# A change to a kernel

A Trainium2 kernel in raw Bass. Each change is traced through the code before it is run; then its result is given, and at the end why.

## The inputs

The reference program's inputs, by name, type and shape:

~~~text
L0_attn_x: float32 [2, 1024, 512]
L0_attn_Wqkv: float32 [512, 384]
L0_attn_bqkv: float32 [384]
L0_attn_Wo: float32 [128, 512]
L0_attn_bo: float32 [512]
L0_ffn_gate_qweight: int32 [64, 1376]
L0_ffn_gate_scales: float32 [4, 1376]
L0_ffn_gate_qzeros: int32 [4, 172]
L0_ffn_gate_g_idx: int32 [512]
L0_ffn_up_qweight: int32 [64, 1376]
L0_ffn_up_scales: float32 [4, 1376]
L0_ffn_up_qzeros: int32 [4, 172]
L0_ffn_up_g_idx: int32 [512]
L0_ffn_down_qweight: int32 [172, 512]
L0_ffn_down_scales: float32 [10, 512]
L0_ffn_down_qzeros: int32 [10, 64]
L0_ffn_down_g_idx: int32 [1376]
~~~

## The kernel

This version passes the check below. Parts that the changes do not touch are left out, as marked.

~~~python
from contextlib import ExitStack
import numpy as np
import concourse.bass as bass
from concourse import mybir
F32 = mybir.dt.float32
F32R = mybir.dt.float32r
BF16 = mybir.dt.bfloat16
I32 = mybir.dt.int32
ALU = mybir.AluOpType
ACT = mybir.ActivationFunctionType
AX_X = mybir.AxisListType.X
P = 128
TOKENS, HID, INTER = 2048, 512, 1376
# ... lines 14 to 16 left out
KT = HID // P
NT = -(-INTER // P)
GK, GD = HID // GROUP, INTER // GROUP
HEAD = HID // 4
# ... lines 21 to 29 left out
UNITS = 3 * NT
QSLOTS = 6
# ... lines 32 to 45 left out
def width(i):
    return min(P, INTER - i * P)
def macaron(nc, x, w_qkv, b_qkv, w_o, b_o, packed, scales, zeros, g_idx, ident, shifts, groups, out):
    ctx = ExitStack()
    with ctx:
# ... lines 51 to 53 left out
        def place(name, shape, dtype, offset=None):
            t = nc.alloc_sbuf_tensor_at(name, shape, dtype, offset=at[0] if offset is None else offset)
            if offset is None:
                at[0] += -(-size_of(shape, dtype) // 32) * 32
            return t
        def placer(first, end):
            here = [first]
            def over(name, shape, dtype):
                t = place(name, shape, dtype, here[0])
# ... lines 63 to 66 left out
        wd = place("wd", [P, NT, 2, HID], F32R)
        blk_at = at[0]
        blk = place("blk", [P, 7, 2, 2, ROWS], F32R)
        ring_at = at[0]
        ring = place("ring", [P, 2, 7, 2, 2, P], F32R)
        h2_at = at[0]
        h2_back = place("h2", [P, NT, ROWS], F32)
        hT_at = at[0]
        hT = place("hT", [P, 3, 2, ROWS], F32R)
        tmp_at = at[0]
        p1s = place("p1s", [P, 2, ROWS], F32)
        u2 = place("u2", [P, 2, ROWS], F32)
        g1 = place("g1", [P, 2, ROWS], F32)
        u3 = place("u3", [P, 2, ROWS], F32)
        tmp_end = at[0]
        xn_at = at[0]
        xn = place("xn", [P, 2, RT, HID], F32)
        xres_at = at[0]
        xres = place("xres", [P, RT, HID], F32)
        scratch_end = at[0]
        idt = place("idt", [P, P], F32)
        shift = place("shift", [P, 1], I32)
        grp = place("grp", [P, 4], F32)
        bqkv = place("bqkv", [P, 3], F32)
        stats = place("stats", [P, 2, RT, 6], F32)
        mv = place("mv", [P, 2, RT, 2], F32)
        rstd = place("rstd", [P, 2, RT], F32)
        nmr = place("nmr", [P, 2, RT], F32)
        mhalf = place("mhalf", [P, RT], F32)
        spare = place("spare", [P, 1], F32)
        mx = place("mx", [P, QT], F32)
        nmx = place("nmx", [P, QT], F32)
        sums = place("sums", [P, QT], F32)
        rinv = place("rinv", [P, QT], F32)
        t24_at = at[0]
        t24 = place("t24", [P, 2, 2, P], F32)
        t13_at = at[0]
        tab_d = place("tab_d", [P, HID], BF16)
        oh_d = place("oh_d", [P, D_COLS], BF16)
        assert at[0] <= nc.sbuf_usable_end, at[0]
        blk_f = place("blk_f", [P, 7, 2, 2, ROWS], F32, blk_at)
        wp = place("wp", [P, NT - 1, 4, 2, 2, P], F32R, blk_at)
        wp_last = place("wp_last", [P, 4, 2, 2, INTER - (NT - 1) * P], F32R, blk_at + (NT - 1) * 8 * HID * 2)
        assert blk_at + (NT - 1) * 8 * HID * 2 + 16 * (INTER - (NT - 1) * P) * 4 <= h2_at + ROWS * 4
        over_h2 = placer(h2_at + ROWS * 4, hT_at)
        xn0 = over_h2("xn0", [P, 2, RT, HID], F32)
# ... lines 113 to 118 stand in the diff
        over_xres = placer(xres_at, scratch_end)
        wf = over_xres("wf", [P, 2, HID], F32)
        hs = over_xres("hs", [P, 2, ROWS], F32)
        wi = place("wi", [P, HID], BF16, t24_at)
        t13 = place("t13", [P, 2, 2, P], F32, t13_at)
        over_wp = placer(blk_at + 7 * 8 * HID * 2, h2_at)
        idx = over_wp("idx", [P, HID + D_COLS], I32)
        idf = over_wp("idf", [P, HID + D_COLS], F32)
        def scratch(name, shape, dtype):
            return over_wp(name, shape, dtype)
        SC = GK * INTER // P
        ZP = 16
        ZC = GK * INTER // PACK // ZP
        SP_D, SC_D = 8 * GD, HID // 8
        ZP_D, ZC_D = 4 * GD, HID // PACK // 4
        cuts = []
        for kind, n_p, n_c, z_p, z_c in (("gu", P, 2 * SC, 2 * ZP, ZC), ("d", SP_D, SC_D, ZP_D, ZC_D)):
            cuts.append((
                scratch(f"sc_{kind}", [P, n_c], F32)[0:n_p, :],
                scratch(f"rest_{kind}", [P, n_c], F32)[0:n_p, :],
                scratch(f"rest2_{kind}", [P, n_c], F32)[0:n_p, :],
                scratch(f"parts_{kind}", [P, 3, n_c], BF16)[0:n_p, :, :],
                scratch(f"zq_{kind}", [P, z_c], I32)[0:z_p, :],
                scratch(f"zi_{kind}", [P, z_c, PACK], I32)[0:z_p, :, :],
                scratch(f"zb_{kind}", [P, z_c, PACK], BF16)[0:z_p, :, :]))
# ... lines 144 to 148 left out
        bo = place("bo", [P, HID], F32, blk_at + (S4 * 4 + 1) * ROWS * 4)
# ... lines 150 to 153 left out
        wo = over_ring("wo", [P, 2, HID], F32R)
# ... lines 155 to 158 left out
        osb = over_tmp("osb", [P, 2, HID], F32)
        oT = over_tmp("oT", [P, 2, 2, 2 * P], F32R)
        over_ring = placer(ring_at, h2_at)
        wq_raw = over_ring("wq_raw", [P, KT, 3 * HEAD], F32)
        wo_raw = over_ring("wo_raw", [P, HID], F32)
        ps = ctx.enter_context(nc.psum_tensor("ps", [P, 8, 512], F32))
        LOW = (0, 4, 4, 0)
        Z_BANK, S_BANK = 2, 3
        def product_bank(q, which):
            return LOW[q] + which
        def plain_bank(half, i, m):
            return 2 * (i % 2) + m if half else 4 + m if i == 0 else m
        def down_bank(q, half, r):
            if q == 0 and half:
                return (3, 2, 0, 1)[r]
            return 4 - LOW[q] + r if half == 0 else LOW[q] + (r - 1) % 4
        def turn_at(q, what, kt):
            if q == 2:
                return {A11: (2, 3), A12: (0, 1), A21: (5, 6), A22: (7, 5)}[what][kt]
            return LOW[q] + (A11, A21, A22, A12).index(what)
        TURN_BANK = (2, 3, 0, 1)
        PT_BANK, PV_BANK, OUT_BANK = 2, 0, 1
# ... lines 181 to 186 stand in the diff
        d_small, d_grp, d_cut_gu, d_cut_d, d_idx_gu, d_idx_d, d_bqkv, d_wq, d_wo, d_bo = (
# ... lines 188 to 193 stand in the diff
        d_row = [None] + [sem(f"d_row{t}") for t in range(1, 12)]
        d_res = [sem(f"d_res{n}") for n in range(RT)]
        d_st = [sem(f"d_st{n}") for n in range(RT)]
        s_gate, s_up, s_sz, s_P1, s_P2, s_P6, s_P7, s_P4, s_P3, s_rows, s_down, s_turn = (
            sem(n) for n in ("s_gate", "s_up", "s_sz", "s_P1", "s_P2", "s_P6", "s_P7", "s_P4", "s_P3", "s_rows", "s_down", "s_turn"))
        s_qkv, s_vturn, s_score, s_pturn, s_pv, s_proj = (
            sem(n) for n in ("s_qkv", "s_vturn", "s_score", "s_pturn", "s_pv", "s_proj"))
        s_silu, s_rhi, s_whi, s_th13, s_th24, s_p1, s_g1, s_g2, s_hhi, s_x21, s_xhi, s_shi = (
            sem(n) for n in ("s_silu", "s_rhi", "s_whi", "s_th13", "s_th24", "s_p1", "s_g1", "s_g2", "s_hhi", "s_x21", "s_xhi", "s_shi"))
        s_ahi, s_qhi, s_qkvhi, s_exp, s_phi, s_ohi, s_out = (
            sem(n) for n in ("s_ahi", "s_qhi", "s_qkvhi", "s_exp", "s_phi", "s_ohi", "s_out"))
        s_unp, s_int, s_wf, s_tab, s_oh, s_h, s_rlo, s_t13, s_tlo13 = (
            sem(n) for n in ("s_unp", "s_int", "s_wf", "s_tab", "s_oh", "s_h", "s_rlo", "s_t13", "s_tlo13"))
        s_u2, s_u3, s_c22, s_c21, s_u1, s_h1, s_hlo, s_sum, s_bn, s_var, s_nmr, s_half, s_xsum, s_xlo, s_slo34 = (
            sem(n) for n in ("s_u2", "s_u3", "s_c22", "s_c21", "s_u1", "s_h1", "s_hlo", "s_sum", "s_bn", "s_var", "s_nmr", "s_half",
                             "s_xsum", "s_xlo", "s_slo34"))
        s_alo, s_qkvlo, s_max, s_nmx, s_plo, s_olo, s_rinv, s_last = (
            sem(n) for n in ("s_alo", "s_qkvlo", "s_max", "s_nmx", "s_plo", "s_olo", "s_rinv", "s_last"))
        s_cst, s_cut, s_ohd, s_rstd, s_wlo, s_t24, s_tlo24, s_h2, s_slo12, s_qlo, s_xb, s_att = (
            sem(n) for n in ("s_cst", "s_cut", "s_ohd", "s_rstd", "s_wlo", "s_t24", "s_tlo24", "s_h2", "s_slo12", "s_qlo", "s_xb", "s_att"))
        s_ln = [sem(f"s_ln{t}") for t in range(12)]
        def f32(ap):
            return ap.bitcast(F32)
# ... lines 217 to 230 left out
        def summed_lo(q, what, kt):
            mine = [s for s in (LOW_TILES if q % 2 else LOW_HALVES) if (s[0] in (S1, S2)) == (what in (S1, S2))]
            return 4 * (q - 1) + mine.index((what, kt)) + 1
        PLAIN_USES = tuple((half, i) for half in range(2) for i in range(NT))
        USES = tuple((0, i) for i in range(NT - 1)) + ((1, 0), (1, 1), (0, NT - 1)) + tuple((1, i) for i in range(2, NT))
        def use(q, half, i):
            return len(USES) * q + (USES if q else PLAIN_USES).index((half, i))
        def unit(u):
            return u % 3, u // 3
        def unit_view(u, flat):
            m, i = unit(u)
            if m == 2:
                return flat[0:width(i), :]
            return flat.rearrange("p (b k c) -> p b k c", b=2, k=2)[:, :, :, 0:width(i)]
        def plain(i):
            return wp_last[:, :, :, :, :] if i == NT - 1 else wp[:, i, :, :, :, :]
        def unit_weights(u, half):
            m, i = unit(u)
            return wd[0:width(i), i, half, :] if m == 2 else plain(i)[:, 2 * m:2 * m + 2, half, :, :]
        q_count = [0] * QSLOTS
        q_ready = []
        for n in range(UNITS):
# ... lines 253 to 258 stand in the diff
            return t[:, :, :, 0:width(i)]
        def ordinal(q, i):
            return NT * (q - 1) + i
        def slot_of(n):
            return (n + 1) % 2
        B_KEPT, ALL_KEPT = 32, 48
        def row_tiles(dram, first):
            return dram[first:first + ROWS, :].rearrange("(r p) c -> p r c", p=P)
        def flat(ap, n_cols):
            return ap.rearrange("g n -> (g n)").rearrange("(p c) -> p c", c=n_cols)
        def spread(indices):
            return indices.rearrange("(o n) -> o n", o=1).to_broadcast([FOLD, indices.shape[0]])
        def table(eng, m, at_row=0):
            if m == 2:
                (_, _, _, parts, _, _, zb), dst, g, done = cuts[1], tab_d, GD, d_tab[3 if at_row else 2]
            else:
                (_, _, _, parts, _, _, zb), dst, g, done, at_row = cuts[0], tab_gu, GK, d_tab[m], FOLD * m
                parts, zb = parts[:, :, m * SC:(m + 1) * SC], zb[m * ZP:(m + 1) * ZP, :, :]
            for j in range(3):
                eng.dma_start(dst[at_row + j * g:at_row + (j + 1) * g, :], parts[:, j, :]).then_inc(done, 16)
            row = at_row + Z_ROW
            eng.dma_start(dst[row:row + g, :], zb.rearrange("p c j -> p (c j)")).then_inc(done, 16)
        def maker(eng, semaphore):
# ... lines 282 to 295 left out
        def unpack_zeros(eng, step, sc, rest, rest2, parts, zq, zi, zb):
            step(*(lambda j=j: eng.tensor_scalar(zi[:, :, j], zq, BITS * j, 15, ALU.logical_shift_right, ALU.bitwise_and)
                   for j in range(PACK)))
            step(lambda: eng.tensor_scalar(zb.rearrange("p c j -> p (c j)"), zi.rearrange("p c j -> p (c j)"),
                                           1.0, None, ALU.add))
# ... lines 301 to 304 left out
        def one_hot(eng, step, cols, which, dst):
            step(lambda: eng.scalar_tensor_tensor(out=dst, in0=idf[:, cols], scalar=grp[:, which:which + 1], in1=dst,
                                                  op0=ALU.is_equal, op1=ALU.add))
        GU_COLS, DOWN_COLS = slice(0, HID), slice(HID, HID + D_COLS)
# ... lines 309 to 314 left out
        def _(sp):
# ... lines 316 to 329 left out
            def load_units(units):
                for u in units:
                    if u >= UNITS:
                        return
                    m, i = unit(u)
                    s = u % QSLOTS
                    if u >= QSLOTS:
                        sp.wait_ge(s_int, u - QSLOTS + 1)
                    for k in range(1 if m == 2 else KT):
                        if m == 2:
                            rows = packed[2][i * 16:i * 16 + width(i) // PACK, :]
                            dst = qs[:, s, :, :].rearrange("p k c -> p (k c)")[0:width(i), :]
                        else:
                            rows = packed[m][k * 16:(k + 1) * 16, i * P:i * P + width(i)]
                            dst = qs[:, s, k, 0:width(i)]
                        n_rows, n_cols = rows.shape
                        src = rows.rearrange("r (o c) -> r o c", o=1).to_broadcast([n_rows, PACK, n_cols])
                        sp.dma_start(dst, src).then_inc(d_q[s], 16)
            def kept(i, parts):
                side = wsaved[i].rearrange("p a (h c) -> p a h c", c=P)[:, parts, :, 0:width(i)]
                return side.rearrange("p a h c -> p (a h c)") if width(i) == P else side.rearrange("p a h c -> p (a h) c")
            def as_kept(i, chip):
                chip = f32(chip)
                return chip.rearrange("p a h k c -> p (a h k c)" if width(i) == P else "p a h k c -> p (a h k) c")
            def save_plain(i):
# ... lines 355 to 360 stand in the diff
                sp.wait_ge(s_tlo24, j + 1)
                sp.dma_start(kept(i, slice(P5, P3)), as_kept(i, t_blocks(i))).then_inc(d_kept[i], 16)
            def load_block(n):
                i = n % NT
                if n < NT:
                    sp.wait_ge(d_kept[i], ALL_KEPT)
                for part, parts in enumerate((slice(0, 4), slice(4, 7))):
                    if n == NT + 2 and part == 0:
                        sp.wait_ge(s_P7, n - 1)
                    elif n >= 2 and n not in (NT, NT + 1):
                        sp.wait_ge((s_P2, s_P3)[part], n - 1)
                    chip = ring[:, slot_of(n), parts, :, :, 0:width(i)]
                    sp.dma_start(as_kept(i, chip), kept(i, parts)).then_inc(d_ring[slot_of(n)][part], 16)
            (sc_gu, _, _, _, zq_gu, _, _), _ = cuts
            for m in range(2):
                sp.dma_start(sc_gu[:, m * SC:(m + 1) * SC], flat(scales[m], SC)).then_inc(d_cut_gu, 16)
            for m in range(2):
                sp.dma_start(zq_gu[m * ZP:(m + 1) * ZP, :], flat(zeros[m], ZC)).then_inc(d_cut_gu, 16)
            sp.dma_start(grp[:, :], groups).then_inc(d_grp, 16)
            sp.dma_start(idt[:, :], ident).then_inc(d_small, 16)
            sp.dma_start(shift[:, :], shifts).then_inc(d_small, 16)
            load_units([0])
            sp.wait_ge(s_cut, CUT_STEPS)
            sp.wait_ge(s_tab, ZERO_STEPS)
            table(sp, 1)
            load_units([1, 2])
            sp.wait_ge(s_cut, 2 * CUT_STEPS)
            sp.wait_ge(s_tab, 2 * ZERO_STEPS)
            table(sp, 2)
            load_units([3, 4, 5])
            load_rows(1, x, ROWS)
            load_units([6, 7])
            table(sp, 2, FOLD)
# ... lines 394 to 399 stand in the diff
            load_rows(2, x, 2 * ROWS)
# ... lines 401 to 411 stand in the diff
                sp.wait_ge(d_kept[i], ALL_KEPT)
            load_block(0)
            load_block(1)
            store_rows(1, stream, ROWS)
            def finish_pair(q, src, dst):
                k = 2 * q + (4 if q >= 2 else 0)
                first = (q % 2) * SEQ
                store_rows(2 * q, dst, first)
                load_residual(k + 1, src, first + ROWS)
                store_rows(2 * q + 1, dst, first + ROWS)
            load_residual(2, x, SEQ)
            for n in range(NT - 2):
                if n == 0:
                    sp.wait_ge(s_turn, turned(1, A12, 1))
                    stored(0)
                    load_rows(4, stream, 0)
                    stored(1)
                    load_rows(5, stream, ROWS)
                load_block(n + 2)
            sp.wait_ge(s_P3, NT - 1)
            sp.dma_start(wq_raw[:, :, :], w_qkv.rearrange("(k p) c -> p k c", p=P)).then_inc(d_wq, 16)
            sp.dma_start(wo_raw[:, :], w_o).then_inc(d_wo, 16)
            sp.wait_ge(s_P3, NT)
            sp.dma_start(bo[:, :], b_o.rearrange("(o n) -> o n", o=1).to_broadcast([P, HID])).then_inc(d_bo, 16)
# ... lines 436 to 491 left out
        def _(pe):
            def product(q, which, bank, slot, i, onto=False):
                w = width(i)
# ... lines 495 to 516 left out
            def down(q, half, i):
                e = use(q, half, i)
                w = width(i)
# ... lines 520 to 527 left out
                mm.then_inc(s_down, 1)
# ... lines 529 to 537 left out
            def plain_product(half, i, m, kts=range(KT), by_tile=False):
                w, x_of = width(i), (xT0, xT1)[half]
                for k in kts:
                    if by_tile:
                        pe.wait_ge(s_rlo, k + 1)
                    mm = passes(ps[0:w, plain_bank(half, i, m), :], lambda h: plain(i)[:, 2 * m + k // 2, h, k % 2, :],
# ... lines 544 to 546 left out
            def scales_zeros(u):
                if u >= UNITS:
                    return
                m, i = unit(u)
                w = width(i)
                if u:
# ... lines 553 to 556 left out
                    pe.wait_ge(s_wf, u)
# ... lines 558 to 568 left out
            def plain_top():
# ... lines 570 to 598 left out
                pe.wait_ge(s_wf, UNITS)
# ... lines 600 to 603 left out
                pe.wait_ge(s_wlo, UNITS)
# ... lines 605 to 871 left out
            pair(2, 1)
            bottom(2)
            pair(3)
            bottom(3)
        @block.scalar
        def _(act):
            def copy(dst, src):
                return act.activation(dst, src, ACT.Copy)
            def ln_apply(t, tiles=range(RT)):
                act.wait_ge(s_nmr, {0: 1, 2: 2, 3: 3}[t])
                for r in tiles:
                    act.activation(x_rows(t)[:, r, :], x_rows(t)[:, r, :], ACT.Identity, bias=nmr[:, t % 2, r:r + 1],
                                   scale=rstd[:, t % 2, r:r + 1]).then_inc(s_ln[t], 1)
            def rows_hi(t):
                for k in range(KT):
                    act.wait_ge(s_turn, KT * t + k + 1)
                    bank = TURN_BANK[k] if t else 4 + k
                    copy((xT0, xT1)[t][:, 0, k, :], ps[:, bank, :]).then_inc(s_rhi, 1)
            def w_hi(u):
                if u >= UNITS:
                    return
                act.wait_ge(s_wf, u + 1)
# ... lines 894 to 905 stand in the diff
                act.wait_ge(s_h, e + 1)
                if e >= 3:
                    act.wait_ge(s_down, e - 2)
                copy(hT[0:w, e % 3, 0, :], hidden(i)[0:w, :] if half else hs[0:w, i % 2, :]).then_inc(s_hhi, 1)
            def plain_top():
                w_hi(1)
                for i in range(NT):
                    w = width(i)
                    act.wait_ge(s_gate, i + 1)
                    if i >= 2:
                        act.wait_ge(s_hlo, i - 1)
                    act.activation(hs[0:w, i % 2, :], ps[0:w, plain_bank(0, i, 0), :], ACT.Silu).then_inc(s_silu, 1)
                    for u in (2, 3) if i == 0 else (3 * i + 3,):
                        w_hi(u)
                    plain_hi(0, i)
                    w_hi(3 * i + 4)
                    w_hi(3 * i + 5)
            def plain_bottom():
                for i in range(NT):
                    w = width(i)
                    if i == NT - 1:
                        act.wait_ge(s_up, 2 * NT)
                    act.wait_ge(s_gate, NT + i + 1)
                    if i == NT - 4:
                        act.wait_ge(d_kept[NT - 1], ALL_KEPT)
                    act.activation(hidden(i)[0:w, :], ps[0:w, plain_bank(1, i, 0), :], ACT.Silu).then_inc(s_silu, 1)
                    if i:
# ... lines 933 to 940 stand in the diff
                copy(blk_f[:, S3, 1, kt, :], ps[:, turn_at(q, A21, kt), :]).then_inc(s_x21, 1)
            def x_hi(q, what, kt):
                act.wait_ge(s_turn, turned(q, what, kt))
                copy(blk[:, what, 0, kt, :], ps[:, turn_at(q, what, kt), :]).then_inc(s_xhi, 1)
            def sum_hi(q, what, kt):
                act.wait_ge(s_xsum, summed(q, what, kt))
                if q == 2 and what == S4 and kt == 1:
                    act.wait_ge(s_xb, 2 * QT)
                copy(blk[:, what, 0, kt, :], blk_f[:, what, 1, kt, :]).then_inc(s_shi, 1)
            def first_out(n):
                act.wait_ge(s_P1, n + 1)
                if n >= 2:
                    act.wait_ge(s_c21, n - 1)
                w = width(n % NT)
                copy(p1s[0:w, n % 2, :], ps[0:w, product_bank(n // NT + 1, 0), :]).then_inc(s_p1, 1)
            def silu_top(n):
                act.wait_ge(s_P2, n + 1)
                if n >= 2:
                    act.wait_ge(s_h1, n - 1)
                if n == NT:
                    act.wait_ge(s_att, 2 * QT - 2)
                w = width(n % NT)
                act.activation(g1[0:w, n % 2, :], ps[0:w, product_bank(n // NT + 1, 0), :], ACT.Silu).then_inc(s_g1, 1)
            def silu_bottom(n):
                i = n % NT
                act.wait_ge(s_c21, n + 1)
                act.activation(hidden(i)[0:width(i), :], hidden(i)[0:width(i), :], ACT.Silu).then_inc(s_g2, 1)
            def top_hi(q, i):
                e, n, w = use(q, 0, i), ordinal(q, i), width(i)
                act.wait_ge(s_h1, n + 1)
                if e >= 3:
                    act.wait_ge(s_down, e - 2)
                copy(hT[0:w, e % 3, 0, :], u2[0:w, n % 2, :]).then_inc(s_hhi, 1)
            def bottom_hi(q, i):
                if q == 0:
                    plain_hi(1, i)
                    return
                e, w = use(q, 1, i), width(i)
                act.wait_ge(s_h2, ordinal(q, i) + 1)
                act.wait_ge(s_down, e - 2)
# ... lines 981 to 1142 left out
        def _(dve):
            def minus(dst, a, b):
                return dve.tensor_tensor(out=dst, in0=a, in1=b, op=ALU.subtract)
            def plus(dst, a, b):
                return dve.tensor_tensor(out=dst, in0=a, in1=b, op=ALU.add)
# ... lines 1148 to 1154 left out
            def ln_var(t):
# ... lines 1156 to 1161 left out
                dve.tensor_scalar(rstd[:, t % 2, :], mv[:, t % 2, :, 1], EPS, None, ALU.add).then_inc(s_var, 1)
# ... lines 1163 to 1171 left out
            def x_sum(q, what, kt):
# ... lines 1173 to 1177 left out
                if what == S1:
                    dve.wait_ge(s_x21, copied(q, kt))
                    plus(dst, turned_tile(A22), a21).then_inc(s_xsum, 1)
                elif what == S3:
                    dve.wait_ge(s_xsum, summed(q, S1, kt))
                    minus(dst, turned_tile(A11), a21).then_inc(s_xsum, 1)
                elif what == S2:
                    dve.wait_ge(s_xsum, summed(q, S1, kt))
                    minus(dst, blk_f[:, S1, 1, kt, :], turned_tile(A11)).then_inc(s_xsum, 1)
                else:
                    dve.wait_ge(s_xsum, summed(q, S2, kt))
                    minus(dst, turned_tile(A12), blk_f[:, S2, 1, kt, :]).then_inc(s_xsum, 1)
            def x_sum_split(what, kt):
# ... lines 1191 to 1195 left out
                if what == S2:
                    dve.wait_ge(s_xsum, summed(2, S1, kt))
                    minus(dst, blk_f[:, S1, 1, kt, :], high).then_inc(s_half, 1)
                    dve.wait_ge(s_half, half)
                    minus(dst, dst, low).then_inc(s_xsum, 1)
                elif what == S4:
                    dve.wait_ge(s_xsum, summed(2, S2, kt))
                    minus(dst, high, blk_f[:, S2, 1, kt, :]).then_inc(s_half, 1)
                    dve.wait_ge(s_half, half)
                    plus(dst, dst, low).then_inc(s_xsum, 1)
                else:
                    dve.wait_ge(s_xsum, summed(2, S1, kt))
                    minus(dst, high, dst).then_inc(s_half, 1)
                    dve.wait_ge(s_half, half)
                    plus(dst, dst, low).then_inc(s_xsum, 1)
            def x_lo(q, what, kt):
                dve.wait_ge(s_xhi, split(q, what, kt))
                minus(blk[:, what, 1, kt, :], ps[:, turn_at(q, what, kt), :], f32(blk[:, what, 0, kt, :])).then_inc(s_xlo, 1)
            def sum_lo(q, what, kt):
                dve.wait_ge(s_shi, summed(q, what, kt))
                minus(blk[:, what, 1, kt, :], blk_f[:, what, 1, kt, :], f32(blk[:, what, 0, kt, :])).then_inc(s_slo34, 1)
            def rows_lo(t):
                dst = (xT0, xT1)[t]
                for k in range(KT):
                    bank = TURN_BANK[k] if t else 4 + k
                    dve.wait_ge(s_rhi, KT * t + k + 1)
                    minus(dst[:, 1, k, :], ps[:, bank, :], f32(dst[:, 0, k, :])).then_inc(s_rlo, 1)
            def unpack(u):
                if u >= UNITS:
                    return
                s = u % QSLOTS
                dve.wait_ge(d_q[s], q_ready[u])
                flat = unit_view(u, qs[:, s, :, :].rearrange("p k c -> p (k c)"))
                dve.tensor_scalar(flat, flat, shift[0:flat.shape[0], 0:1], 15, ALU.logical_shift_right,
                                  ALU.bitwise_and).then_inc(s_unp, 1)
            def dequantise(u, unpack_next=True):
                if u >= UNITS:
                    return
                flat = unit_view(u, qs[:, u % QSLOTS, :, :].rearrange("p k c -> p (k c)"))
                dve.wait_ge(s_unp, u + 1)
                dve.wait_ge(s_sz, u + 1)
                minus(unit_view(u, wi[:, :]), flat, unit_view(u, ps[:, Z_BANK, :])).then_inc(s_int, 1)
# ... lines 1238 to 1243 stand in the diff
                    unpack(u + 1)
            def plain_lo(half, i):
                e, w = use(0, half, i), width(i)
                dve.wait_ge(s_hhi, e + 1)
                minus(hT[0:w, e % 3, 1, :], hidden(i)[0:w, :] if half else hs[0:w, i % 2, :], f32(hT[0:w, e % 3, 0, :]))\
                    .then_inc(s_hlo, 1)
            def plain_top():
                dequantise(1)
                dve.wait_ge(s_ohd, 2)
                one_hot(dve, hots, DOWN_COLS, 1, oh_d[:, :])
                for i in range(NT):
                    w = width(i)
                    for u in (2, 3, 4) if i == 0 else (3 * i + 3,):
                        dequantise(u)
                    dve.wait_ge(s_up, i + 1)
                    dve.wait_ge(s_silu, i + 1)
                    dve.tensor_tensor(out=hs[0:w, i % 2, :], in0=hs[0:w, i % 2, :], in1=ps[0:w, plain_bank(0, i, 1), :],
                                      op=ALU.mult).then_inc(s_h, 1)
                    if i:
                        dequantise(3 * i + 4)
                    if i == 2:
                        ln_stats(1)
                    if i == 4:
                        ln_var(1)
                    if i == 6:
                        ln_apply(1)
# ... lines 1270 to 1285 stand in the diff
                dve.wait_ge(s_th13, j + 1)
                minus(t_blocks(i)[:, 0:4:2, 1, :, :], t, f32(t_blocks(i))[:, 0:4:2, 0, :, :]).then_inc(s_tlo13, 1)
            def plain_bottom():
                for i in range(NT):
                    w = width(i)
                    dve.wait_ge(s_up, NT + i + 1)
                    dve.wait_ge(s_silu, NT + i + 1)
                    dve.tensor_tensor(out=hidden(i)[0:w, :], in0=hidden(i)[0:w, :], in1=ps[0:w, plain_bank(1, i, 1), :],
                                      op=ALU.mult).then_inc(s_h, 1)
                    if i:
                        first_blocks_lo(i - 1)
                    first_blocks(i)
                    if i in (1, 2, 4, 5):
                        ln_stats(2 if i < 3 else 3, (0, 1) if i in (1, 4) else (2, 3))
                    if i in (2, 5):
# ... lines 1301 to 1308 stand in the diff
                dve.wait_ge(s_p1, n + 1)
                dve.wait_ge(s_P6, n + 1)
                plus(u2[0:w, n % 2, :], ps[0:w, product_bank(n // NT + 1, 1), :], p1s[0:w, n % 2, :]).then_inc(s_u2, 1)
            def up_bottom(n):
                w, q = width(n % NT), n // NT + 1
                if n >= 2:
                    dve.wait_ge(s_h2, n - 1)
                dve.wait_ge(s_P7, n + 1)
                plus(u3[0:w, n % 2, :], ps[0:w, product_bank(q, 1), :], p1s[0:w, n % 2, :]).then_inc(s_u3, 1)
                dve.wait_ge(s_u3, n + 1)
                plus(u3[0:w, n % 2, :], ps[0:w, product_bank(q, 2), :], u3[0:w, n % 2, :]).then_inc(s_c22, 1)
            def gate_bottom(n):
                i = n % NT
                w = width(i)
                dve.wait_ge(s_P4, n + 1)
                plus(hidden(i)[0:w, :], ps[0:w, product_bank(n // NT + 1, 1), :], p1s[0:w, n % 2, :]).then_inc(s_c21, 1)
            def up_top(n):
                w = width(n % NT)
                dve.wait_ge(s_P3, n + 1)
                plus(u2[0:w, n % 2, :], ps[0:w, product_bank(n // NT + 1, 2), :], u2[0:w, n % 2, :]).then_inc(s_u1, 1)
                dve.wait_ge(s_u1, n + 1)
                dve.wait_ge(s_g1, n + 1)
                dve.tensor_tensor(out=u2[0:w, n % 2, :], in0=u2[0:w, n % 2, :], in1=g1[0:w, n % 2, :], op=ALU.mult)\
                    .then_inc(s_h1, 1)
            def top_lo(q, i):
                e, n, w = use(q, 0, i), ordinal(q, i), width(i)
                dve.wait_ge(s_hhi, e + 1)
                minus(hT[0:w, e % 3, 1, :], u2[0:w, n % 2, :], f32(hT[0:w, e % 3, 0, :])).then_inc(s_hlo, 1)
            def bottom_lo(q, i):
                if q == 0:
                    plain_lo(1, i)
                    return
                e, w = use(q, 1, i), width(i)
                dve.wait_ge(s_hhi, e + 1)
                minus(hT[0:w, e % 3, 1, :], hidden(i)[0:w, :], f32(hT[0:w, e % 3, 0, :])).then_inc(s_hlo, 1)
            def residual(q, half):
                g = 2 * q + half
                k = g + (4 if q >= 2 else 0)
                for r in range(RT):
                    if r < RT - 1:
                        dve.wait_ge(s_rows, (RT - 1) * g + r + 1)
                    else:
                        dve.wait_ge(s_down, use(q, half, NT - 1) + 1)
                    dve.wait_ge(d_res[r], 16 * (k + 1))
                    dve.scalar_tensor_tensor(out=xres[:, r, :], in0=ps[:, down_bank(q, half, r), :], scalar=0.5, in1=xres[:, r, :],
                                             op0=ALU.mult, op1=ALU.add).then_inc(s_sum, 1)
# ... lines 1355 to 1395 left out
            def t_lo(a, kts):
                dst = x_turned(a)
                for k in kts:
                    dve.wait_ge(s_ahi, KT * a + k + 1)
                    minus(dst[:, 1, k, :], ps[:, TURN_BANK[k], :], f32(dst[:, 0, k, :])).then_inc(s_alo, 1)
# ... lines 1401 to 1433 left out
            def p_lo(b, j):
                m, g = QT * b + j, j // 2
                for half in range(2):
                    dve.wait_ge(s_phi, 2 * m + half + 1)
                    at_ = (slice(4 * half, 4 * half + 4), slice((j % 2) * P, (j % 2 + 1) * P))
                    minus(pT[:, g % 2, 1, at_[0], at_[1]], ps[:, PT_BANK + half, :].rearrange("p (k c) -> p k c", k=4),
# ... lines 1440 to 1443 left out
            def total(b, j):
# ... lines 1445 to 1448 left out
                dve.scalar_tensor_tensor(out=xres[:, j % RT, :], in0=ps[:, out_bank(b, j), :], scalar=rinv[:, j:j + 1],
                                         in1=xres[:, j % RT, :], op0=ALU.mult, op1=ALU.add).then_inc(s_last, 1)
            def qk_lo(a, j, dst):
# ... lines 1452 to 1454 left out
                dve.scalar_tensor_tensor(out=dst[:, 1, cols], in0=ps[:, (Q_BANK, K_BANK)[j][half], :], scalar=bqkv[:, j:j + 1],
                                         in1=f32(dst[:, 0, cols]), op0=ALU.add, op1=ALU.subtract).then_inc(s_qkvlo, 1)
            def v_lo(a):
# ... lines 1458 to 1460 left out
                minus(v[:, 1, rows_, :].rearrange("p c d -> p (c d)"), ps[:, VT_BANK[half], :],
                      f32(v[:, 0, rows_, :]).rearrange("p c d -> p (c d)")).then_inc(s_qkvlo, 1)
            def heads_out(b, g):
                dve.wait_ge(s_ohi, 4 * b + g + 1)
                minus(oT[:, g % 2, 1, :], ps[:, PV_BANK, 0:2 * P], f32(oT[:, g % 2, 0, :])).then_inc(s_olo, 1)
# ... lines 1466 to 1525 left out
                    sum_lo(2, what, kt)
            up_bottom(NT)
            gate_bottom(NT)
            up_top(NT)
            top_lo(2, 0)
            pair(2, 1)
            bottom(2)
            pair(3)
            bottom(3)
        @block.gpsimd
        def _(pool):
            def minus(dst, a, b):
                return pool.tensor_tensor(out=dst, in0=a, in1=b, op=ALU.subtract)
            def deviation(t):
                pool.wait_ge(s_var, 2 * (t + 1))
                pool.tensor_tensor(out=rstd[:, t % 2, :], in0=rstd[:, t % 2, :], in1=mhalf[:, :], op=ALU.pow).then_inc(s_rstd, 1)
            def ln_apply(t, tiles=range(RT)):
                pool.wait_ge(s_rstd, t + 1)
                for r in tiles:
                    pool.tensor_scalar(x_rows(t)[:, r, :], x_rows(t)[:, r, :], mv[:, t % 2, r, 0:1], rstd[:, t % 2, r:r + 1],
                                       ALU.subtract, ALU.mult).then_inc(s_ln[t], 1)
            def w_lo(u):
                pool.wait_ge(s_whi, u + 1)
# ... lines 1549 to 1565 stand in the diff
                pool.wait_ge(s_shi, summed(q, what, kt))
                pool.wait_ge(s_xsum, summed(q, S2 if what == S1 else S4, kt))
                minus(blk[:, what, 1, kt, :], blk_f[:, what, 1, kt, :], f32(blk[:, what, 0, kt, :])).then_inc(s_slo12, 1)
            def hidden_bottom(n):
                i = n % NT
                w = width(i)
                pool.wait_ge(s_g2, n + 1)
                pool.wait_ge(s_c22, n + 1)
                pool.tensor_tensor(out=hidden(i)[0:w, :], in0=hidden(i)[0:w, :], in1=u3[0:w, n % 2, :], op=ALU.mult).then_inc(s_h2, 1)
            def pair(q):
                t = {1: 4, 2: 10}.get(q)
                for i in range(NT):
                    if t and i in (4, 7):
                        deviation(t + (i == 7))
                        ln_apply(t + (i == 7))
                    hidden_bottom(ordinal(q, i))
            def bottom(q):
                for kt in range(2):
                    for what in (S1, S2):
                        sum_lo(q + 1, what, kt)
            _, (sc_d, _, _, _, zq_d, _, _) = cuts
            pool.dma_start(sc_d, flat(scales[2], SC_D)).then_inc(d_cut_d, 16)
# ... lines 1588 to 1603 left out
            for u in range(UNITS):
# ... lines 1605 to 1613 left out
            for k in range(KT):
                pool.wait_ge(s_qhi, k + 1)
                minus(wq[:, 1, k, :], wq_raw[:, k, :], f32(wq[:, 0, k, :])).then_inc(s_qlo, 1)
            pool.wait_ge(s_qhi, KT + 1)
            minus(wo[:, 1, :], wo_raw[:, :], f32(wo[:, 0, :])).then_inc(s_qlo, 1)
            pool.wait_ge(d_bo, 16)
            def add_bias(b, tiles):
                for j in tiles:
                    r = j % RT
                    pool.wait_ge(d_res[r], 16 * (5 + 2 * b + j // RT))
                    pool.tensor_tensor(out=xres[:, r, :], in0=xres[:, r, :], in1=bo[:, :], op=ALU.add).then_inc(s_xb, 1)
            def total(b, j):
                pool.wait_ge(s_out, QT * b + j + 1)
                pool.tensor_tensor(out=xres[:, j % RT, :], in0=xres[:, j % RT, :], in1=osb[:, j % 2, :], op=ALU.add)\
# ... lines 1628 to 1649 left out
def kernel(**inputs):
# ... lines 1651 to 1654 left out
    def take(name, a):
        a = np.ascontiguousarray(a)
        arrays[name] = a
        return nc.dram_tensor(name, a.shape, mybir.dt.from_np(a.dtype), kind="ExternalInput").ap()
# ... lines 1659 to 1664 left out
    out = nc.dram_tensor("out_0", (TOKENS, HID), F32, kind="ExternalOutput").ap()
# ... lines 1666 to 1672 left out
~~~

## The check

Each version is built for the chip and then run in the instruction-level simulator with its race detector on. The run must end, and the outputs must be finite and agree with the reference within bounds. A version can fail by a data race, a semaphore race, a deadlock, NaN or inf, wrong values, a read of memory that it has not written, or a refusal by the build. The simulator fills memory that was never written with NaN and refuses most reads of bytes that still belong to an earlier tile.

## Change 1, to the kernel above

~~~diff
--- before.py
+++ after.py
@@ -113,6 +113,7 @@
         tab_gu = over_h2("tab_gu", [P, INTER], BF16)
         oh_gu = over_h2("oh_gu", [P, HID], BF16)
         t_last = place("t_last", [P, 4, 2, 2, INTER - (NT - 1) * P], F32R, h2_at + ROWS * 4)
+        full = place("full", [P, 2, 4, 2, P], F32, hT_at)
         xT0 = place("xT0", [P, 2, KT, ROWS], F32R, xn_at)
         xT1 = place("xT1", [P, 2, KT, ROWS], F32R, tmp_at)
         qs = place("qs", [P, QSLOTS, KT, P], I32, tmp_at)
@@ -181,6 +182,7 @@
         Q_BANK, K_BANK, V_BANK, VT_BANK = (5, 1), (6, 4), (4, 0), (7, 0)
         QKV_ORDER = ((2, 0, 1), (1, 2, 0))
         wsaved = nc.dram_tensor("wsaved", [NT, P, 7, 4 * P], F32, kind="Internal").ap()
+        wfull = nc.dram_tensor("wfull", [NT, P, 2, HID], F32, kind="Internal").ap()
         stream = nc.dram_tensor("stream", [2 * TOKENS, HID], F32, kind="Internal").ap()
         def sem(name):
             return ctx.enter_context(nc.semaphore(name))
@@ -188,6 +190,8 @@
             sem(n) for n in ("d_small", "d_grp", "d_cut_gu", "d_cut_d", "d_idx_gu", "d_idx_d", "d_bqkv", "d_wq", "d_wo", "d_bo"))
         d_q = [sem(f"d_q{n}") for n in range(QSLOTS)]
         d_tab = [sem(f"d_tab{n}") for n in range(4)]
+        d_full = [sem(f"d_full{n}") for n in range(2)]
+        d_back = [sem(f"d_back{n}") for n in range(2)]
         d_kept = [sem(f"d_kept{n}") for n in range(NT)]
         d_ring = [[sem(f"d_ring{n}{part}") for part in range(2)] for n in range(2)]
         d_x0 = [sem(f"d_x0{n}") for n in range(RT)]
@@ -253,6 +257,12 @@
             q_count[n % QSLOTS] += 16 * (1 if n % 3 == 2 else KT)
             q_ready.append(q_count[n % QSLOTS])
         T_ORDER = (NT - 1,) + tuple(range(NT - 1))
+        def full_slot(j):
+            return 1 - j % 2
+        def full_blocks(j):
+            return full[:, full_slot(j), :, :, 0:width(T_ORDER[j])]
+        def full_saves(u):
+            return 16 * len([v for v in range(u % 2, u, 2) if v % 3 < 2])
         def t_blocks(i):
             return t_last[:, :, :, :, :] if i == NT - 1 else plain(i)
         def fp32_t(t, i):
@@ -355,6 +365,22 @@
                 sp.wait_ge(s_wlo, 3 * i + 2)
                 sp.dma_start(kept(i, slice(P1, P2 + 1)), as_kept(i, plain(i)[:, 0:2, :, :, :])).then_inc(d_kept[i], 16)
                 sp.dma_start(kept(i, slice(P3, P3 + 1)), as_kept(i, plain(i)[:, 3:4, :, :, :])).then_inc(d_kept[i], 16)
+            def save_full(i):
+                for m in range(2):
+                    u = 3 * i + m
+                    sp.wait_ge(s_wf, u + 1)
+                    sp.dma_start(unit_view(u, wfull[i, :, m, :]), unit_view(u, wf[:, u % 2, :])).then_inc(d_full[u % 2], 16)
+            def load_full(j):
+                i = T_ORDER[j]
+                if j < 2:
+                    sp.wait_ge(s_down, NT if full_slot(j) else NT - 1)
+                else:
+                    sp.wait_ge(s_t13, j - 1)
+                    sp.wait_ge(s_t24, 2 * (j - 1))
+                for n in range(2):
+                    sp.wait_ge(d_full[n], full_saves(UNITS + 1 - n))
+                sp.dma_start(full_blocks(j).rearrange("p b k c -> p (b k) c"),
+                             wfull[i].rearrange("p m (b c) -> p (m b) c", c=P)[:, :, 0:width(i)]).then_inc(d_back[full_slot(j)], 16)
             def save_t(j):
                 i = T_ORDER[j]
                 sp.wait_ge(s_tlo13, j + 1)
@@ -394,6 +420,7 @@
             sp.dma_start(bqkv[:, :], b_qkv.rearrange("(j p) -> p j", p=P), allow_slow_non_contiguous=True).then_inc(d_bqkv, 16)
             load_units([8, 9])
             for i in range(NT):
+                save_full(i)
                 save_plain(i)
                 load_units((3 * i + 10, 3 * i + 11, 3 * i + 12))
             sp.wait_ge(s_up, NT)
@@ -401,11 +428,16 @@
             sp.wait_ge(s_wlo, UNITS)
             sp.wait_ge(s_hlo, NT)
             load_residual(0, x, 0)
+            load_full(0)
+            load_full(1)
             load_rows(3, x, 3 * ROWS)
+            load_full(2)
             save_t(0)
             store_rows(0, stream, 0)
             load_residual(1, x, ROWS)
             for j in range(1, NT):
+                if j + 2 < NT:
+                    load_full(j + 2)
                 save_t(j)
             sp.wait_ge(s_up, 2 * NT)
             for i in (NT - 4, NT - 3, NT - 2, NT - 1):
@@ -894,12 +926,12 @@
                 copy(unit_weights(u, 0), unit_view(u, wf[:, u % 2, :])).then_inc(s_whi, 1)
             def t_blocks_hi(j):
                 i = T_ORDER[j]
-                act.wait_ge(s_t13, 3 * j + 3)
+                act.wait_ge(s_t13, j + 1)
                 if i < NT - 1:
                     act.wait_ge(s_up, NT + i + 1)
                     act.wait_ge(d_kept[i], B_KEPT)
                 copy(t_blocks(i)[:, 0:4:2, 0, :, :], fp32_t(t13, i)).then_inc(s_th13, 1)
-                act.wait_ge(s_t24, 4 * j + 4)
+                act.wait_ge(s_t24, 2 * j + 2)
                 copy(t_blocks(i)[:, 1:4:2, 0, :, :], fp32_t(t24, i)).then_inc(s_th24, 1)
             def plain_hi(half, i):
                 e, w = use(0, half, i), width(i)
@@ -933,8 +965,11 @@
                         t_blocks_hi(i - 1)
                     if i in (5, 6, 8, 9):
                         ln_apply(2 if i < 7 else 3, (0, 1) if i in (5, 8) else (2, 3))
-                    if i in (3, 4):
-                        plain_hi(1, i - 3)
+                    if i == 3:
+                        plain_hi(1, 0)
+                act.wait_ge(s_t13, NT - 1)
+                act.wait_ge(s_t24, 2 * (NT - 1))
+                plain_hi(1, 1)
                 t_blocks_hi(NT - 1)
             def x21(q, kt):
                 act.wait_ge(s_turn, turned(q, A21, kt))
@@ -1238,6 +1273,8 @@
                 dve.wait_ge(s_int, u + 1)
                 if u >= 2:
                     dve.wait_ge(s_wlo, u - 1)
+                    if (u - 2) % 3 < 2:
+                        dve.wait_ge(d_full[u % 2], full_saves(u))
                 dve.tensor_tensor(out=unit_view(u, wf[:, u % 2, :]), in0=unit_view(u, wi[:, :]),
                                   in1=unit_view(u, ps[:, S_BANK, :]), op=ALU.mult).then_inc(s_wf, 1)
                 if unpack_next:
@@ -1270,16 +1307,12 @@
                     plain_lo(0, i)
                     dequantise(3 * i + 5)
             def first_blocks(j):
-                i = T_ORDER[j]
-                t, b = fp32_t(t13, i), f32(plain(i))
+                b = full_blocks(j)
                 if j:
-                    dve.wait_ge(s_t24, 4 * j - 3)
+                    dve.wait_ge(s_t24, 2 * j - 1)
                     dve.wait_ge(s_tlo13, j)
-                minus(t, b[:, 2:4, 0, :, :], b[:, 0:4:2, 0, :, :]).then_inc(s_t13, 1)
-                dve.wait_ge(s_t13, 3 * j + 1)
-                plus(t, t, b[:, 2:4, 1, :, :]).then_inc(s_t13, 1)
-                dve.wait_ge(s_t13, 3 * j + 2)
-                minus(t, t, b[:, 0:4:2, 1, :, :]).then_inc(s_t13, 1)
+                dve.wait_ge(d_back[full_slot(j)], 16 * (j // 2 + 1))
+                minus(fp32_t(t13, T_ORDER[j]), b[:, 2:4, :, :], b[:, 0:4:2, :, :]).then_inc(s_t13, 1)
             def first_blocks_lo(j):
                 i = T_ORDER[j]
                 t = fp32_t(t13, i)
@@ -1301,8 +1334,9 @@
                         ln_var(2 if i < 3 else 3)
                     if i in (4, 7):
                         ln_shift(2 if i < 5 else 3)
-                    if i in (4, 5):
-                        plain_lo(1, i - 4)
+                    if i == 4:
+                        plain_lo(1, 0)
+                plain_lo(1, 1)
                 first_blocks_lo(NT - 1)
             def middle(n):
                 w = width(n % NT)
@@ -1549,17 +1583,13 @@
                 minus(unit_weights(u, 1), unit_view(u, wf[:, u % 2, :]), f32(unit_weights(u, 0))).then_inc(s_wlo, 1)
             def second_blocks(j):
                 i = T_ORDER[j]
-                t1, t, b = fp32_t(t13, i), fp32_t(t24, i), f32(plain(i))
+                t1, t, b = fp32_t(t13, i), fp32_t(t24, i), full_blocks(j)
                 if j:
                     pool.wait_ge(s_tlo24, j)
-                pool.wait_ge(s_t13, 3 * j + 3)
-                minus(t[:, 0, :, :], b[:, 3, 0, :, :], t1[:, 0, :, :]).then_inc(s_t24, 1)
-                pool.wait_ge(s_t24, 4 * j + 1)
-                pool.tensor_tensor(out=t[:, 0, :, :], in0=t[:, 0, :, :], in1=b[:, 3, 1, :, :], op=ALU.add).then_inc(s_t24, 1)
-                pool.wait_ge(s_t24, 4 * j + 2)
-                minus(t[:, 1, :, :], b[:, 1, 0, :, :], t[:, 0, :, :]).then_inc(s_t24, 1)
-                pool.wait_ge(s_t24, 4 * j + 3)
-                pool.tensor_tensor(out=t[:, 1, :, :], in0=t[:, 1, :, :], in1=b[:, 1, 1, :, :], op=ALU.add).then_inc(s_t24, 1)
+                pool.wait_ge(s_t13, j + 1)
+                minus(t[:, 0, :, :], b[:, 3, :, :], t1[:, 0, :, :]).then_inc(s_t24, 1)
+                pool.wait_ge(s_t24, 2 * j + 1)
+                minus(t[:, 1, :, :], b[:, 1, :, :], t[:, 0, :, :]).then_inc(s_t24, 1)
                 pool.wait_ge(s_th24, j + 1)
                 minus(t_blocks(i)[:, 1:4:2, 1, :, :], t, f32(t_blocks(i))[:, 1:4:2, 0, :, :]).then_inc(s_tlo24, 1)
             def sum_lo(q, what, kt):
~~~

### Trace

1. Hunks in order.
   - `full` F32 [P,2,4,2,P] at `hT_at`: 8192 bytes per partition over hT.
   - DRAM `wfull` [11,P,2,512].
   - Semaphores `d_full[2]`, `d_back[2]`.
   - Helpers `full_slot`, `full_blocks`, `full_saves`.
   - SP `save_full` (wf to wfull) and `load_full` (wfull to full).
   - SP: `save_full(i)` heads each trip of the save loop.
   - SP: `load_full(0)`, `(1)`, `(2)`, then `(j + 2)`, placed around `save_t`.
   - ACT `t_blocks_hi`: thresholds become `j + 1` and `2 * j + 2`.
   - ACT `plain_hi(1, 1)` moves after the loop with two waits.
   - DVE `dequantise`: a wait on `d_full` before wf is rewritten.
   - DVE `first_blocks`: one subtraction from `full`.
   - DVE `plain_lo(1, 1)` moves after the loop.
   - Pool `second_blocks`: two subtractions, with s_t24 rising by 2 per call.

2. Shapes. NT = 11 and UNITS = 33. `unit_view(u, ...)` for m < 2 gives [P,2,2,w], on both wf and `wfull[i, :, m, :]`. In `load_full`, `"p m (b c) -> p (m b) c"` gives 8 runs of w columns, index 4m + 2b + k. The destination merges (b k) of `full[:, slot, :, :, 0:w]`, with block 2m + b. That matches the block order of `plain(i)[:, 2 * m:2 * m + 2, half, :, :]`. The new differences select 2:4, 0:4:2, 3 and 1 as the old ones did. These F32 SBUF operands suit DVE and Pool. The values close.

3. Overlap of `full` with hT. With 512 fp32 rows (a whole PSUM bank is copied into one `blk_f` or xT row), one hT slot takes 2 * 512 * 4 = 4096 bytes, and so does one `full` slot. Use e = 9 is in hT slot 0, e = 10 in slot 1, e = 11 in slot 2, e = 12 in slot 0 and e = 13 in slot 1. `load_full(0)` writes slot 1 after `s_down` >= 11, so e = 10 is consumed. `load_full(1)` writes slot 0 after `s_down` >= 10, so e = 9 is consumed. `plain_hi(1, 0)` uses slot 2, outside `full`. `plain_hi(1, 1)` uses slot 0, whose last `full` user is j = 9. Its waits s_t13 >= 10 and s_t24 >= 20 cover both readers. Use 13 follows `t_blocks_hi(10)`, which waits for 11 and 22. This closes.

4. Reuse inside `full`. `load_full(2)` waits s_t13 >= 1 and s_t24 >= 2, which are the reads of j = 0. `load_full(6)` waits 5 and 10, through j = 4. `load_full(10)` waits 9 and 18, through j = 8. The reader's count `16 * (j // 2 + 1)` is 16 for j = 0 and 1, and 96 for j = 10, one load per pair. This closes.

5. Does the new DVE wait meet SP's issue order? `dequantise(u)` runs `minus(...).then_inc(s_int, 1)`, waits s_int and s_wlo, then `dve.wait_ge(d_full[u % 2], full_saves(u))`, and only then writes wf.
   - u = 0 and u = 1: no such wait.
   - u = 2: (2 - 2) % 3 = 0 < 2, so it waits. `full_saves(2)` counts range(0, 2, 2) = [0] and gives 16. DVE needs `d_full[0]` >= 16.
   - The one increment of `d_full` is in `save_full`. Unit 0's copy is issued by `save_full(0)`, in trip 0 of SP's loop.

6. What does SP do before trip 0? The printed line before the loop is `load_units([8, 9])`. With QSLOTS = 6, `load_units` runs `sp.wait_ge(s_int, u - QSLOTS + 1)`.
   - u = 8: s_int >= 3. Unit 2's subtraction comes before the new wait, so s_int reaches 3 and this passes.
   - u = 9: s_int >= 4. The fourth increment is the subtraction of `dequantise(3)`.
   - `plain_top` on DVE runs `for u in (2, 3, 4) if i == 0`, so `dequantise(3)` follows `dequantise(2)` on the same engine. The skill's TensorE page gives VectorE a strict FIFO queue, so unit 3 cannot pass the blocked unit 2.

7. Can anything break the ring? DVE in `dequantise(2)` waits for d_full[0] = 16, from SP's `save_full(0)`. SP in `load_units([8, 9])` waits for s_int = 4, from DVE's `dequantise(3)`. The printed code raises `s_int` only in `dequantise`, one per unit in order, and `d_full` is new and raised only by `save_full`. No branch skips u = 9, since 9 < 33 and 9 >= 6. The cycle depends on no timing.

8. Would later trips do better? Trip i ends with `load_units((3 * i + 10, 3 * i + 11, 3 * i + 12))`, whose last wait is s_int >= 3i + 7, the subtraction of unit 3i + 6. Before that, `dequantise(3i + 5)` has u - 2 = 3i + 3, with m = 0, and waits for a copy issued in `save_full(i + 1)`, after those loads. For i = 0, SP waits for s_int 7 while DVE sits in unit 5 at s_int 6. The same ring recurs on every later trip that loads a unit 3i + 12, so step 7 is not a lone prologue slip.

9. The end of wf's life. Unit 31 (m = 1, i = 10) is in wf slot 1. No unit 33 exists, so `dequantise` never waits for its copy. `load_residual(0, x, 0)` then writes xres, which overlays wf, after waits on s_up, s_wlo and s_hlo. The `d_full` waits of `load_full(0)` come later. The skill's DMA page says two DMAs need the first's completion semaphore between them and that nothing orders DMAs across the 16 engines. Part of `load_residual` is left out, but it predates `d_full`. This is a possible race, far behind the point of step 7.

10. The residual order. `load_full(3)` follows `store_rows(0, ...)` on SP; where DVE calls `residual(0, 0)` is left out, so nothing is concluded there.

11. Weighing. The layouts, slot reuse and counts of `full` hold. The race of step 9 would be met only after all units. The ring of steps 5 to 7 is met at unit 2 on every schedule: SP holds before its first save, while DVE waits for that save. The forecast is that the kernel stops with SP at s_int >= 4 and DVE at d_full[0] >= 16, a deadlock.

Verdict before the run: it deadlocks (chance of passing: 3 in 100).

### Result

The version deadlocked.

~~~text
DeadlockException: Deadlock detected!
simulate(): machine quiescent with 64 timeline(s) still parked — deadlock:
  core 0 I-182: parked on SemWait { wait: SyncWait { sync_type: semaphore, id: 200, ant_name: Some("s_int"), wait_mode: sem_ge_imm, wait_value: Some(4), wait_reg: None }, receive_overhead_ns: 0 }
  core 0 I-5551: parked on SemWait { wait: SyncWait { sync_type: semaphore, id: 201, ant_name: Some("s_wf"), wait_mode: sem_ge_imm, wait_value: Some(3), wait_reg: None }, receive_overhead_ns: 8 }
  core 0 I-6722: parked on SemWait { wait: SyncWait { sync_type: semaphore, id: 120, ant_name: Some("d_full0"), wait_mode: sem_ge_imm, wait_value: Some(16), wait_reg: None }, receive_overhead_ns: 7 }
[cut]
~~~

## Trying a fix

Steps 5 to 8 found it: SP is parked at `s_int` 4, DVE at `d_full0` 16, a third timeline at `s_wf` 3. `save_full(i)` must precede the load of unit 3i + 9. Step 9's copy may need its wait before xres; step 10's store may likewise block `load_full(3)`.

~~~diff
--- before.py
+++ after.py
@@ -378,6 +378,4 @@
                     sp.wait_ge(s_t13, j - 1)
                     sp.wait_ge(s_t24, 2 * (j - 1))
-                for n in range(2):
-                    sp.wait_ge(d_full[n], full_saves(UNITS + 1 - n))
                 sp.dma_start(full_blocks(j).rearrange("p b k c -> p (b k) c"),
                              wfull[i].rearrange("p m (b c) -> p (m b) c", c=P)[:, :, 0:width(i)]).then_inc(d_back[full_slot(j)], 16)
@@ -419,13 +417,16 @@
             table(sp, 2, FOLD)
             sp.dma_start(bqkv[:, :], b_qkv.rearrange("(j p) -> p j", p=P), allow_slow_non_contiguous=True).then_inc(d_bqkv, 16)
-            load_units([8, 9])
+            load_units([8])
             for i in range(NT):
                 save_full(i)
+                load_units([3 * i + 9])
                 save_plain(i)
-                load_units((3 * i + 10, 3 * i + 11, 3 * i + 12))
+                load_units((3 * i + 10, 3 * i + 11))
             sp.wait_ge(s_up, NT)
             load_rows(2, x, 2 * ROWS)
             sp.wait_ge(s_wlo, UNITS)
             sp.wait_ge(s_hlo, NT)
+            for n in range(2):
+                sp.wait_ge(d_full[n], full_saves(UNITS + 1 - n))
             load_residual(0, x, 0)
             load_full(0)
@@ -434,10 +435,10 @@
             load_full(2)
             save_t(0)
-            store_rows(0, stream, 0)
-            load_residual(1, x, ROWS)
             for j in range(1, NT):
                 if j + 2 < NT:
                     load_full(j + 2)
                 save_t(j)
+            store_rows(0, stream, 0)
+            load_residual(1, x, ROWS)
             sp.wait_ge(s_up, 2 * NT)
             for i in (NT - 4, NT - 3, NT - 2, NT - 1):
~~~

Before SP waits for s_int 3i + 4, both copies of trip i are issued; they need only s_wf 3i + 2, reached with units already loaded. Every unit is still loaded once, in order. The final `d_full` totals now stand before xres overwrites wf. The late store keeps its order with `load_residual(1)`. The main risk is left-out code: an engine that needs that residual before the last `save_t`, or another order hidden by the first ring. Chance of passing: 77 in 100.

The patched version passed the check.

The run confirms that the patched version ends with right values; it was not run on a chip. Putting `save_full(i)` before unit 3i + 9's load cures the ring. The late `store_rows(0, stream, 0)`, with `load_residual(1, x, ROWS)` behind it, rests on a guess at left-out lines and adds order that no run showed to be needed. Neither that hunk nor the earlier `d_full` waits were tested alone.

## Why change 1 failed

The rule is from the code: a wait must not stand, on its own queue, ahead of an instruction that another engine needs done before it can raise the awaited count. The loads also stood early in the passing kernel, but wf was then freed by `s_wlo` alone, which Pool raises and no SP instruction does. A chip would hang too (not run): the semaphore cycle is in the program, and the skill makes VectorE strict FIFO.

The trace in hindsight. Steps 5 to 7 decided it. Step 8 holds as well: the later trips that load a unit 3i + 12 had the same ring.

Step 9 overstates its source where it says "two DMAs need the first's completion semaphore between them". The Trainium skill's DMA page asks this for a DMA that reads what an earlier one wrote; here a load overwrites what a save reads. Within one queue of one SDMA engine, the later write comes after the earlier read, but nothing orders the two across engines.

The doubt of step 9 was therefore worth closing, and the patched version does so: the `d_full` totals are awaited before `load_residual(0, x, 0)`. The pass does not show whether the old place was a race: the first run stopped before it, and the body of `load_residual` is left out. The question of step 10 also stays open, since the first run stopped before the store and the patched version moved it.

The layout and slot reuse of steps 3 and 4 were kept by the patched version, which passed.

To carry over. When a buffer's reuse starts to wait on a DMA that another queue issues, list the waits ahead of that DMA on its queue and check that none needs, directly or through other engines, a later step of the waiting engine, in the prologue and in a middle trip.
